# A change to a kernel

A Trainium2 kernel in Tile. Each change is traced through the code before it is run; then its result is given, and at the end why.

## The inputs

From the reference program:

~~~python
kernel_name = 'mk_seq_postln_d2_jaxref_r4_2a3e0e'
~~~

The reference program's inputs, by name, type and shape:

~~~text
L0_attn_x: float32 [8, 512, 256]
L0_attn_Wq: float32 [256, 256]
L0_attn_Wk: float32 [256, 256]
L0_attn_Wv: float32 [256, 256]
L0_attn_Wo: float32 [256, 256]
L0_ffn_w_red: float32 [256, 16]
L0_ffn_wg: float32 [8, 16]
L0_ffn_W1: float32 [8, 256, 512]
L0_ffn_b1: float32 [8, 512]
L0_ffn_W2: float32 [8, 512, 256]
L0_ffn_b2: float32 [8, 256]
L1_attn_qkv_w: float32 [256, 768]
L1_attn_qkv_b: float32 [768]
L1_attn_rq_w: float32 [256, 64]
L1_attn_rq_b: float32 [64]
L1_attn_rkv_w: float32 [256, 128]
L1_attn_rkv_b: float32 [128]
L1_attn_rout_w: float32 [64, 256]
L1_attn_rout_b: float32 [256]
L1_attn_out_w: float32 [256, 256]
L1_attn_out_b: float32 [256]
L1_attn_gl_w: float32 [16, 1]
L1_attn_gr_w: float32 [16, 1]
L1_ffn_ln_g: float32 [256]
L1_ffn_ln_b: float32 [256]
L1_ffn_bn_g: float32 [256]
L1_ffn_bn_b: float32 [256]
L1_ffn_bn_mean: float32 [256]
L1_ffn_bn_var: float32 [256]
L1_ffn_Wr: float32 [256, 8]
L1_ffn_br: float32 [8]
L1_ffn_W_down: float32 [8, 256, 64]
L1_ffn_b_down: float32 [8, 64]
L1_ffn_W_up: float32 [8, 64, 256]
L1_ffn_b_up: float32 [8, 256]
~~~

## The kernel

This version passes the check below. Parts that the changes do not touch are left out, as marked.

~~~python
from contextlib import ExitStack
import numpy as np
import concourse.bass as bass
import concourse.tile as tile
from concourse import mybir
from concourse.masks import make_identity
from concourse._compat import with_exitstack
F32 = mybir.dt.float32
BF16 = mybir.dt.bfloat16
I32 = mybir.dt.int32
AF = mybir.ActivationFunctionType
ALU = mybir.AluOpType
AX = mybir.AxisListType
PSUM = bass.MemoryType.PSUM
P = 128
S = 512
NT = S // P
D = 256
NC = D // P
HD = 16
E = 8
HID = 512
NHC = HID // P
B = 8
T = B * S
NSLOT = T // P + E - 1
LD = 64
NLAT = 64
LH = 4
FH = 64
EPS = 1e-5
BIG = 1.0e30
QSCALE = 0.25
SHIFT = 40.0
ORDERED = {
# ... lines 36 to 41 left out
def postln_d2_kernel(ctx: ExitStack, tc: tile.TileContext, a, out):
# ... lines 43 to 45 left out
    const = ctx.enter_context(tc.tile_pool(name="const", bufs=1))
    wts = ctx.enter_context(tc.tile_pool(name="wts", bufs=1))
    tok = ctx.enter_context(tc.tile_pool(name="tok", bufs=4))
    feat = ctx.enter_context(tc.tile_pool(name="feat", bufs=4))
    tmp = ctx.enter_context(tc.tile_pool(name="tmp", bufs=4))
    ppool = ctx.enter_context(tc.tile_pool(name="ppool", bufs=4))
    qkp = ctx.enter_context(tc.tile_pool(name="qkp", bufs=3))
    evp = ctx.enter_context(tc.tile_pool(name="evp", bufs=1))
    junkp = ctx.enter_context(tc.tile_pool(name="junkp", bufs=1))
    dram = ctx.enter_context(tc.tile_pool(name="dram", bufs=2, space=bass.MemoryType.DRAM))
    small = ctx.enter_context(tc.tile_pool(name="small", bufs=2))
    ps_a = ctx.enter_context(tc.tile_pool(name="ps_a", bufs=3, space=PSUM))
    ps_v = ctx.enter_context(tc.tile_pool(name="ps_v", bufs=1, space=PSUM))
    ps_f = ctx.enter_context(tc.tile_pool(name="ps_f", bufs=1, space=PSUM))
    def pair_a():
        return ps_a.tile([P, 2, S], F32, tag="a", name="pair_a")
    def bank_v():
        return ps_v.tile([P, S], F32, tag="v", name="bank_v")
    def bank_f():
        return ps_f.tile([P, S], F32, tag="f", name="bank_f")
    def load(shape, src, name, eng=None, pool=wts):
        t = pool.tile(shape, F32, tag=name, name=name)
        (eng or nc.sync).dma_start(t, src)
        return t
    def rows(ap):
        return ap.rearrange("(c p) n -> p c n", p=P)
    def column(ap):
        return ap.rearrange("(c p) -> p c", p=P)
    def spread(ap, n):
        return ap.unsqueeze(0).to_broadcast([P, n])
    def tokens(ap):
        return ap.rearrange("(t p) d -> p t d", p=P)
    ident = const.tile([P, P], F32, tag="ident", name="ident")
    make_identity(nc, ident)
    def load_x(b):
        t = tok.tile([P, NT, D], F32, tag="k", name="x_sb")
        nc.sync.dma_start(t, tokens(a["x"][b]))
        return t
    x_next = load_x(0)
    wqkv0 = wts.tile([P, NC, 3 * D], F32, tag="wqkv", name="wqkv0")
    wq0, wk0, wv0 = (wqkv0[:, :, i * D : (i + 1) * D] for i in range(3))
    nc.sync.dma_start(wq0, rows(a["wqT"]))
    nc.scalar.dma_start(wk0, rows(a["wkT"]))
    rot = load([P, P], a["c_rot"], "rot")
    cos = load([P, S], a["c_cos"], "cos", nc.scalar)
    sin = load([P, S], a["c_sin"], "sin")
    nc.scalar.dma_start(wv0, rows(a["wvT"]))
    pm = load([P, 4], a["c_pm"], "pm")
    maskc = load([P, P], a["c_maskc"], "maskc", nc.scalar)
    wo0 = load([P, NC, D], rows(a["woT"]), "wo")
    wred = load([P, NC, HD], rows(a["w_red"]), "wred", nc.scalar)
    wg = load([E, HD], a["wg"], "wg")
    iota8 = load([P, E], a["c_iota8"], "iota8", nc.scalar)
    iotap = load([P, 1], a["c_iotap"], "iotap")
    b1c = load([P, NHC, E], a["b1T"], "b1c")
    tri = load([P, P], a["c_tri"], "tri")
    iotae = load([P, E], a["c_iotae"], "iotae", nc.scalar)
    iotam = load([P, T // P], a["c_iotam"], "iotam")
    cum = load([P, E, E], a["c_cum"], "cum", nc.scalar)
    tid = load([P, B * NT], a["c_tid"], "tid")
    wdown = a["W_down"].rearrange("e d h -> (e d) h")
    bdown = a["b_down"].rearrange("e (h u) -> (e h) u", u=1)
    wup = a["W_up"].rearrange("e h d -> (e h) d")
    bup = a["b_up"]
    identb = const.tile([P, P], BF16, tag="identb", name="identb")
    nc.vector.tensor_copy(identb, ident)
    maskb = const.tile([P, P], BF16, tag="maskb", name="maskb")
    nc.vector.tensor_copy(maskb, maskc)
    neghalf = const.tile([P, 1], F32, tag="neghalf", name="neghalf")
    nc.gpsimd.memset(neghalf, -0.5)
    vps = []
    for i in range(2):
        vp = const.tile([P, NT, D // HD, 2 * HD], F32, tag=f"vp{i}", name=f"vp{i}")
        nc.gpsimd.memset(vp, 1.0)
        vps.append(vp)
    mxs = []
    for g in range(2):
        mx = const.tile([P, NT, 4, 2 * HD], F32, tag=f"mx{g}", name=f"mx{g}")
# ... lines 124 to 126 left out
    zero = const.tile([32, 64], F32, tag="zero", name="zero")
    nc.gpsimd.memset(zero, 0.0)
    den_d, rec_d = [], []
    for i in range(2):
        den_d.append(dram.tile([2, 4, S], F32, tag=f"den{i}", name=f"den{i}", bufs=1))
        rec = dram.tile([2, 4, 2, S], F32, tag=f"rec{i}", name=f"rec{i}", bufs=1)
        for par in range(2):
# ... lines 134 to 137 left out
    ones = const.tile([P, P], F32, tag="ones", name="ones")
    nc.gpsimd.memset(ones, 1.0)
    oh = const.tile([P, B, NT, E], F32, tag="oh", name="oh")
    score = const.tile([P, B, NT], F32, tag="score", name="score")
    place = const.tile([P, B, NT], F32, tag="place", name="place")
    run = const.tile([P, E], F32, tag="run", name="run")
    nc.vector.tensor_copy(run, iotae)
    ys = dram.tile([NSLOT * P, D], F32, tag="ys", name="ys", bufs=1)
    x1d = dram.tile([T + 1, D], F32, tag="x1d", name="x1d", bufs=1)
    nc.sync.dma_start(x1d[T:, :].rearrange("r (h k) -> (r h) k", k=64), zero[0:4, :])
    order = dram.tile([E * T, 1], F32, tag="order", name="order", bufs=1)
    free = tmp.tile([P, S], F32, tag="t", name="free")
    nc.gpsimd.memset(free, float(T))
    nc.sync.dma_start(order.rearrange("(p k) u -> p (k u)", p=P), free[:, 0 : E * T // P])
    def rsqrt_eps(dst, src, n):
        nc.gpsimd.tensor_scalar(dst, src, EPS, 1.0, ALU.add, ALU.mult)
        nc.gpsimd.tensor_tensor(dst, dst, neghalf.to_broadcast([P, n]), ALU.pow)
    wgsq = small.tile([E, HD], F32, tag="wgsq", name="wgsq")
    nc.vector.tensor_tensor(wgsq, wg, wg, ALU.mult)
    wgn = small.tile([E, 1], F32, tag="wgn", name="wgn")
    nc.vector.tensor_reduce(wgn, wgsq, AX.X, ALU.add)
    half = small.tile([E, 1], F32, tag="half", name="half")
# ... lines 160 to 166 left out
    wgT = const.tile([HD, E], F32, tag="wgT", name="wgT")
# ... lines 168 to 171 left out
    turn = [0]
    def later(units, fn):
        waiting.append([units, fn])
    def step(gen):
        try:
            debt[0] -= next(gen)
            return True
        except StopIteration:
            queue.remove(gen)
            return False
    def other(share):
        for w in list(waiting):
            w[0] -= 1
            if w[0] <= 0:
                waiting.remove(w)
                w[1]()
        debt[0] = min(debt[0] + share, 2.0 * share)
        while queue and debt[0] > 0:
            turn[0] ^= 1
            step(queue[turn[0] % min(2, len(queue))])
    def finish(gen):
        while gen in queue:
            step(gen)
    def drain():
        while waiting or queue:
            while waiting:
                waiting.pop(0)[1]()
            if queue:
                step(queue[0])
        debt[0] = 0.0
    def to_features(src, dst):
        for c in range(NC):
            pt = bank_f()
            for t in range(NT):
                nc.tensor.transpose(
                    pt[:, t * P : (t + 1) * P], src[:, t, c * P : (c + 1) * P], ident
                )
            nc.scalar.copy(dst[:, c, :], pt)
            yield 0.8
    def project_T(dst_ps, w, col, xT, m=P):
        for kc in range(NC):
            nc.tensor.matmul(
                dst_ps, w[:, kc, col : col + m], xT[:, kc, :],
                start=(kc == 0), stop=(kc == NC - 1),
            )
    def layernorm(dst, src):
        mv = small.tile([P, NT, 2], F32, tag="mv", name="mv")
        for t in range(NT):
            st = small.tile([P, 6], F32, tag="st", name="st", bufs=4)
            nc.vector.bn_stats(st, src[:, t, :])
            nc.vector.bn_aggr(mv[:, t, :], st)
            if t == 1:
                yield 0.2
        rs = small.tile([P, NT], F32, tag="rs", name="rs")
        rsqrt_eps(rs, mv[:, :, 1], NT)
        nm = small.tile([P, NT], F32, tag="nm", name="nm")
        nc.gpsimd.tensor_tensor(nm, mv[:, :, 0], rs, ALU.mult)
        nc.gpsimd.tensor_scalar(nm, nm, -1.0, 1.0, ALU.mult, ALU.mult)
        yield 0.2
        for t in range(NT):
            nc.scalar.activation(
                dst[:, t, :], src[:, t, :], AF.Identity, bias=nm[:, t : t + 1],
                scale=rs[:, t : t + 1],
            )
            if t == 1:
                yield 0.2
    def values(vp, w, col, xT, bias):
        for tt in range(NT // 2):
            ps = bank_f()
            for i in range(2):
                t = 2 * tt + i
                for kc in range(NC):
                    nc.tensor.matmul(
                        ps[:, i * D : (i + 1) * D], xT[:, kc, t * P : (t + 1) * P],
                        w[:, kc, col : col + D], start=(kc == 0), stop=(kc == NC - 1),
                    )
            sv = ps.rearrange("p (t g u d) -> p t g u d", t=2, u=2, d=HD)
            dv = vp[:, 2 * tt : 2 * tt + 2].rearrange("p t (g u) d -> p t g u d", u=2)
            for u in range(2):
                dst, src = dv[:, :, :, u, u * HD : (u + 1) * HD], sv[:, :, :, u, :]
                if bias is None:
                    nc.scalar.copy(dst, src)
                else:
                    bv = bias.rearrange("p (g u d) -> p g u d", u=2, d=HD)[:, :, u, :]
                    nc.vector.tensor_tensor(
                        dst, src, bv.unsqueeze(1).to_broadcast([P, 2, D // HD // 2, HD]), ALU.add
                    )
            yield 1.8
    def scores_max(lay, seq, g, unit):
        c, par = g // 2, g % 2
        qk, mx = seq["qk"][c], mxs[par]
        col = HD * (1 - par)
        pairs = [pair_a() for _ in range(2)]
        at = 0
        for qt in unit:
            k0, nk = lay["keys"][qt]
            for s in range(4):
                st = slice(32 * s, 32 * s + 32)
                nc.tensor.matmul(
                    pairs[s // 2][:, s % 2, at : at + nk], qk[st, 0, par, qt * P : (qt + 1) * P],
                    qk[st, 1, par, k0 : k0 + nk], start=True, stop=not lay["causal"],
                    skip_group_check=True,
                )
            at += nk
        if lay["causal"]:
            at = 0
            for qt in unit:
                nk = lay["keys"][qt][1]
                at += nk
                for s in range(4):
                    nc.tensor.matmul(
                        pairs[s // 2][:, s % 2, at - P : at], identb, maskb, start=False,
                        stop=True, skip_group_check=True,
                    )
        at = 0
        for qt in unit:
            nk = lay["keys"][qt][1]
            for u in range(2):
                if lay["causal"]:
                    nc.vector.tensor_reduce(
                        mx[:, qt, 2 * u : 2 * u + 2, col], pairs[u][:, :, at : at + nk],
                        AX.X, ALU.max,
                    )
                    continue
                for j in range(2):
                    junk = junkp.tile([P, 2 * P], F32, tag="junk", name="junk")
                    nc.vector.tensor_tensor_reduce(
                        out=junk[:, 0:nk], in0=pairs[u][:, j, at : at + nk],
                        in1=maskw if nk > P else maskw0, scale=1.0, scalar=-3.0e38,
                        op0=ALU.add, op1=ALU.max,
                        accum_out=mx[:, qt, 2 * u + j, col : col + 1],
                    )
            at += nk
    def take_max(seq, g):
        c, par = g // 2, g % 2
        mt = bank_f()
        for qt in range(NT):
            nc.tensor.transpose(
                mt[:, qt * P : (qt + 1) * P], mxs[par][:, qt].rearrange("p s r -> p (s r)"), ident
            )
        q = seq["qk"][c][:, 0, par, :]
        nc.vector.scalar_tensor_tensor(q, mt, -1.0, q, ALU.mult, ALU.add)
    def weights(lay, seq, g, unit):
        c, par = g // 2, g % 2
        qk = seq["qk"][c]
        pairs = [pair_a() for _ in range(2)]
        at = 0
        for kt in unit:
            q0, nq = lay["queries"][kt]
            for s in range(4):
                st = slice(32 * s, 32 * s + 32)
                nc.tensor.matmul(
                    pairs[s // 2][:, s % 2, at : at + nq], qk[st, 1, par, kt * P : (kt + 1) * P],
                    qk[st, 0, par, q0 : q0 + nq], start=True, stop=True, skip_group_check=True,
                )
            at += nq
        pts = []
        for u in range(2):
            pT = ppool.tile([P, 2, S], F32, tag="p", name="pT")
            nc.scalar.activation(pT[:, :, 0:at], pairs[u][:, :, 0:at], AF.Exp)
            pts.append(pT)
        for u in range(2):
            col = 0
            for kt in unit:
                nq = lay["queries"][kt][1]
                for i, (cq, ck, base) in enumerate(lay["select"]):
                    if i * P < nq:
                        seg = pts[u][:, :, col + i * P : col + (i + 1) * P]
                        nc.gpsimd.affine_select(
                            seg, seg, [[0, 2], [cq, P]], ALU.is_ge, 0.0, base=base,
                            channel_multiplier=ck,
                        )
                col += nq
        return pts
    def weighted(lay, seq, g, unit, pts, av):
        c, par = g // 2, g % 2
        at = 0
        for kt in unit:
            q0, nq = lay["queries"][kt]
            for s in range(4):
                nc.tensor.matmul(
                    av[32 * s : 32 * s + 32, q0 : q0 + nq],
                    seq["vp"][:, kt, 8 * c + 2 * s + par, :], pts[s // 2][:, s % 2, at : at + nq],
                    start=(kt == 0), stop=(kt == lay["last"]), skip_group_check=True,
                )
            at += nq
    def normalise(seq, c, ev):
        den, rec = den_d[c], rec_d[c]
        for par in range(2):
            nc.sync.dma_start(den[par], ev[16 * (1 - par) :: 32, par, :])
        dn = small.tile([64, 64], F32, tag="dn", name="dn")
        nc.sync.dma_start(dn, den.rearrange("p s (h k) -> (p s h) k", k=64))
        rc = evp.tile([P, 2, S], F32, tag="rc", name="rc")
        def reciprocals():
            nc.vector.tensor_scalar(dn, dn, 1e-30, None, ALU.max)
            nc.vector.reciprocal(dn, dn)
            for par in range(2):
                nc.sync.dma_start(
                    rec[par, :, par, :].rearrange("s (h k) -> s h k", k=64),
                    dn[32 * par : 32 * par + 32, :],
                )
                nc.sync.dma_start(
                    rc[:, par, :],
                    rec[par].rearrange("s z q -> (s z) q").unsqueeze(1).to_broadcast([8, 16, S]),
                )
            later(3, product)
        def product():
            nc.gpsimd.tensor_tensor(ev[:, 0, :], ev[:, 0, :], rc[:, 0, :], ALU.mult)
            nc.vector.tensor_tensor(ev[:, 1, :], ev[:, 1, :], rc[:, 1, :], ALU.mult)
            later(1, total)
        def total():
            nc.vector.tensor_tensor(seq["oT"][:, c, :], ev[:, 0, :], ev[:, 1, :], ALU.add)
            seq["done"] += 1
        later(3, reciprocals)
    def attention(lay, seqs, prepare, conclude, share):
        groups = [(b, g) for b in range(nb) for g in range(4)]
        def begin(b):
            seqs[b] = {"done": 0}
            gen = prepare(b, seqs[b])
            queue.append(gen)
            return gen
        nu = len(lay["k_units"])
        steps = [(n, k) for n in range(len(groups)) for k in range(nu)]
        ready = {0: begin(0)}
        def maxima(i):
            n, k = steps[i]
            b, g = groups[n]
            finish(ready[b])
            scores_max(lay, seqs[b], g, lay["q_units"][k])
        late = []
        def products():
            seq, g, unit, pts, av = late.pop()
            weighted(lay, seq, g, unit, pts, av)
            if unit is not lay["k_units"][-1]:
                return
            if g % 2 == 0:
                seq["ev"] = evp.tile([P, 2, S], F32, tag="ev", name="ev")
            nc.scalar.copy(seq["ev"][:, g % 2, :], av)
            if g % 2 == 1:
                normalise(seq, g // 2, seq["ev"])
        for i in range(nu + 1):
            maxima(i)
        take_max(seqs[0], 0)
        for i, (n, k) in enumerate(steps):
            b, g = groups[n]
            seq = seqs[b]
            if k == 0 and g == 0:
                if b + 1 < nb:
                    ready[b + 1] = begin(b + 1)
                if b > 0:
                    queue.append(conclude(b - 1, seqs[b - 1]))
                seq["oT"] = feat.tile([P, NC, S], F32, tag="f", name="oT")
            unit = lay["k_units"][k]
            pts = weights(lay, seq, g, unit)
            if i + nu + 1 < len(steps):
                maxima(i + nu + 1)
            other(share)
            if late:
                products()
            if k == 0:
                av = bank_v()
            late.append((seq, g, unit, pts, av))
            other(share)
            if k == nu - 1 and n + 1 < len(groups):
                take_max(seqs[groups[n + 1][0]], groups[n + 1][1])
            if lay["third"]:
                other(share)
        products()
        drain()
        queue.append(conclude(nb - 1, seqs[nb - 1]))
        drain()
# ... lines 443 to 455 left out
    def first_argmax(dl, oh, n):
        eq = small.tile([P, n, E], F32, tag="eq", name="eq")
        nc.vector.tensor_scalar(eq, dl, 0.0, None, ALU.is_equal)
        io = iota8.unsqueeze(1).to_broadcast([P, n, E])
        nc.vector.tensor_tensor(eq, eq, io, ALU.mult)
        mn = small.tile([P, n], F32, tag="mn", name="mn")
        nc.vector.tensor_reduce(mn, eq, AX.X, ALU.min)
        if oh is not None:
            nc.vector.tensor_tensor(oh, io, mn.unsqueeze(2).to_broadcast([P, n, E]), ALU.is_equal)
        return mn
    def indirect(out, out_index, in_, in_index):
        return nc.gpsimd.indirect_dma_start(
            out=out, in_=in_,
            out_offset=out_index if out_index is None else bass.IndirectOffsetOnAxis(ap=out_index, axis=0),
            in_offset=in_index if in_index is None else bass.IndirectOffsetOnAxis(ap=in_index, axis=0),
        )
    lay0 = {
        "causal": True, "last": 2, "third": False,
        "keys": [(0, (qt + 1) * P) for qt in range(NT)],
        "queries": [(kt * P, S - kt * P) for kt in range(NT)],
        "q_units": [(3,), (2, 0), (1,)], "k_units": [(0,), (1, 3), (2,)],
        "select": [(1, -1, 0)],
    }
    def layer0_prepare(b, seq):
        nonlocal x_next
        seq["x"] = x = x_next
        if b + 1 < nb:
            x_next = load_x(b + 1)
        xT = feat.tile([P, NC, S], F32, tag="f", name="xT")
        yield from to_features(x, xT)
        seq["qk"] = []
        for c in range(NC):
            qk = qkp.tile([P, 2, 2, S], F32, tag="qk", name="qk")
            seq["qk"].append(qk)
            for j, (w, scale) in enumerate(((wq0, QSCALE), (wk0, 1.0))):
                ps = bank_f()
                project_T(ps, w, c * P, xT)
                raw = tmp.tile([P, S], F32, tag="t", name="raw")
                nc.scalar.activation(raw, ps, AF.Copy, scale=scale)
                rc = tmp.tile([P, S], F32, tag="t", name="rcos")
                nc.gpsimd.tensor_tensor(rc, raw, cos, ALU.mult)
                yield 1.8
                rp = bank_f()
                nc.tensor.matmul(rp, rot, raw, start=True, stop=True)
                rs = tmp.tile([P, S], F32, tag="t", name="rsin")
                nc.vector.tensor_tensor(rs, rp, sin, ALU.mult)
                yield 0.9
                nc.vector.tensor_tensor(rs, rs, rc, ALU.add)
                for par in range(2):
                    if j == 0:
                        nc.gpsimd.tensor_scalar(
                            qk[:, j, par, :], rs, pm[:, par : par + 1], 1.0, ALU.mult, ALU.mult
                        )
                    else:
                        nc.gpsimd.tensor_scalar(
                            qk[:, j, par, :], rs, pm[:, par : par + 1], pm[:, 2 + par : 3 + par],
                            ALU.mult, ALU.add,
                        )
                yield 0.2
        seq["vp"] = vps[b % 2]
        yield from values(seq["vp"], wv0, 0, xT, None)
    def layer0_conclude(b, seq):
# ... lines 518 to 523 left out
        xT = feat.tile([P, NC, S], F32, tag="f", name="x1T")
# ... lines 525 to 527 left out
        xr_sb = tmp.tile([P, S], F32, tag="t", name="xr_sb")
# ... lines 529 to 537 left out
        mx = small.tile([P, NT], F32, tag="lmx", name="lmx")
        nc.vector.tensor_reduce(mx, lgv, AX.X, ALU.max)
        dl = small.tile([P, NT, E], F32, tag="dl", name="dl")
        nc.vector.tensor_tensor(dl, lgv, mx.unsqueeze(2).to_broadcast([P, NT, E]), ALU.subtract)
        ex = small.tile([P, NT, E], F32, tag="ex", name="ex")
# ... lines 543 to 545 left out
        den = small.tile([P, NT], F32, tag="rden", name="rden")
# ... lines 547 to 558 left out
        rank = small.tile([P, NT, E], F32, tag="rank", name="rank")
# ... lines 560 to 565 left out
        pi = small.tile([P, NT], I32, tag="pi", name="pi")
# ... lines 567 to 571 left out
        more = small.tile([P, E], F32, tag="more", name="more")
# ... lines 573 to 575 left out
    def layer0_slots(w1, w2):
        def one(shape, name, dt=F32):
            return const.tile(shape, dt, tag=name, name=name)
        def over(ap, n):
            return ap.unsqueeze(1).to_broadcast([P, n, E])
        b2b = qkp.tile([P, 2, 2, S], F32, tag="qk", name="b2b").rearrange("p a b (u d) -> p (a b u) d", d=D)
# ... lines 582 to 584 left out
        big = ppool.tile([P, 2, S], F32, tag="p", name="big")
        bigv = big.rearrange("p u k -> p (u k)")
# ... lines 587 to 610 left out
        listed = ppool.tile([P, 2, S], F32, tag="p", name="listed")
        indirect(listed[:, 0, 0:P], None, order.rearrange("(r k) u -> r (k u)", k=P), rowi)
        diag = tmp.tile([P, S], F32, tag="t", name="diag")
# ... lines 614 to 619 left out
        nc.tensor.transpose(lt[:, 0:P], listed[:, 0, 0:P], ident)
        ri = one([P, NSLOT], "ri", I32)
        nc.vector.tensor_copy(ri, lt[:, 0:NSLOT])
        xgs, hgs, pss = {}, {}, {}
        def fetch(j):
            xgs[j] = tmp.tile([P, S], F32, tag="t", name="xg")
            indirect(xgs[j][:, 0:D], None, x1d, ri[:, j : j + 1])
        for j in range(3):
            fetch(j)
        eq = one([P, NSLOT, E], "eqj")
        ejb = one([P, NSLOT], "ejb")
        nc.vector.tensor_scalar(ejb, ep[:, 0:NSLOT], -float(E), None, ALU.add)
        nc.vector.tensor_tensor(
            eq, ejb.unsqueeze(2).to_broadcast([P, NSLOT, E]), over(iota8, NSLOT), ALU.is_equal
        )
        prod = bigv[:, 0 : NSLOT * E].rearrange("p (j e) -> p j e", e=E)
        b1j = one([P, NSLOT, NHC], "b1j")
        for hc in range(NHC):
            nc.vector.tensor_tensor(prod, eq, over(b1c[:, hc, :], NSLOT), ALU.mult)
            nc.vector.tensor_reduce(b1j[:, :, hc], prod, AX.X, ALU.add)
        def gathered(j):
            pt = bank_v()
            for c in range(NC):
                nc.tensor.transpose(
                    pt[:, c * P : (c + 1) * P], xgs[j][:, c * P : (c + 1) * P], ident
                )
            nc.scalar.copy(xgs[j][:, D:S], pt[:, 0:D])
        def hidden(j):
            ps = pss[j] = pair_a()
            for kc in range(NC):
                nc.tensor.matmul(
                    ps[:, 0, :], xgs[j][:, D + kc * P : D + (kc + 1) * P],
                    w1[:, bass.ds(es[j], 1), kc, :].rearrange("p e h -> p (e h)"),
                    start=(kc == 0), stop=(kc == NC - 1),
                )
            hgs[j] = ppool.tile([P, 2, S], F32, tag="p", name="hg")
            nc.vector.tensor_copy(hgs[j][:, 0, :], ps[:, 0, :])
        def activated(j):
            h, g, ps = hgs[j][:, 0, :], hgs[j][:, 1, :], pss[j]
            for hc in range(NHC):
                nc.tensor.transpose(ps[:, 1, hc * P : (hc + 1) * P], h[:, hc * P : (hc + 1) * P], ident)
            for hc in range(NHC):
                nc.scalar.activation(
                    g[:, hc * P : (hc + 1) * P], ps[:, 1, hc * P : (hc + 1) * P], AF.Gelu,
                    bias=b1j[:, j, hc : hc + 1],
                )
        def outputs(j):
            g = hgs[j][:, 1, :]
            yp = bank_f()
            for hc in range(NHC):
                nc.tensor.matmul(
                    yp[:, 0:D], g[:, hc * P : (hc + 1) * P],
                    w2[:, hc, bass.ds(es[j], 1), :].rearrange("p e d -> p (e d)"),
                    start=(hc == 0), stop=(hc == NHC - 1),
                )
            y = tok.tile([P, NT, D], F32, tag="k", name="yj")[:, 0, :]
            nc.vector.tensor_tensor(
                y, yp[:, 0:D], b2b[:, bass.ds(es[j], 1), :].rearrange("p e d -> p (e d)"), ALU.add
            )
            nc.sync.dma_start(ys[j * P : (j + 1) * P, :], y)
        es = {}
        def expert(j):
            es[j] = nc.values_load(
                ei[0:1, j : j + 1],
                engines=[mybir.EngineType.PE, mybir.EngineType.DVE],
                min_val=0, max_val=E - 1,
            )
# ... lines 687 to 710 left out
    with tc.tile_pool(name="experts", bufs=1) as experts:
        w1 = experts.tile([P, E, NC, HID], F32, tag="w1", name="w1")
        w2 = experts.tile([P, NHC, E, D], F32, tag="w2", name="w2")
# ... lines 714 to 716 left out
        with tc.manual_schedule(engines=ORDERED):
            attention(lay0, {}, layer0_prepare, layer0_conclude, SHARE0)
            wqkv = load([P, NC, 3 * D], rows(a["qkv_w"]), "wqkv")
            wo1 = load([P, NC, D], rows(a["out_w"]), "wo")
            yi = layer0_slots(w1, w2)
    w1p = ctx.enter_context(tc.tile_pool(name="w1p", bufs=1))
    tok1 = ctx.enter_context(tc.tile_pool(name="tok1", bufs=5))
    rem1 = ctx.enter_context(tc.tile_pool(name="rem1", bufs=3))
    def load1(shape, src, name):
        return load(shape, src, name, pool=w1p)
    bqk = load1([P, 4], column(a["qkv_b"][0 : 2 * D]), "bqk")
    bvb = load1([P, D], spread(a["qkv_b"][2 * D : 3 * D], D), "bvb")
    maskw = load1([P, 2 * P], a["c_maskw"], "maskw")
    maskw0 = load1([P, P], a["c_maskw0"], "maskw0")
    rowm = load1([P, 2], a["c_rowm"], "rowm")
    rqw = load1([P, NC, LD], rows(a["rq_w"]), "rqw")
# ... lines 733 to 743 left out
    glr = w1p.tile([P, 2], F32, tag="glr", name="glr")
# ... lines 745 to 756 left out
    qsc = w1p.tile([P, 2], F32, tag="qsc", name="qsc")
    nc.vector.tensor_scalar(qsc, pm[:, 0:2], QSCALE, None, ALU.mult)
    qkb = w1p.tile([P, 2, NC, 2], F32, tag="qkb", name="qkb")
# ... lines 760 to 765 left out
    gl = w1p.tile([P, P], F32, tag="gl", name="gl")
    gr = w1p.tile([P, P], F32, tag="gr", name="gr")
    nc.vector.tensor_scalar(gl, hblk, glr[:, 0:1], None, ALU.mult)
    nc.vector.tensor_scalar(gr, hblk, glr[:, 1:2], None, ALU.mult)
    bna = w1p.tile([P, NC], F32, tag="bna", name="bna")
    rsqrt_eps(bna, bnv, NC)
    nc.vector.tensor_tensor(bna, bna, bng, ALU.mult)
    lay1 = {
        "causal": False, "last": NT - 1, "third": True,
        "keys": [(0, P)] + [((qt - 1) * P, 2 * P) for qt in range(1, NT)],
        "queries": [(kt * P, 2 * P) for kt in range(NT - 1)] + [((NT - 1) * P, P)],
        "q_units": [(1, 2), (3, 0)], "k_units": [(0, 1), (2, 3)],
        "select": [(1, -1, -1), (-P, P + 1, -1)],
    }
    def latent(xT, seq):
        pool = small.tile([P, NC, 2, NLAT], F32, tag="pool", name="pool", bufs=1)
        nc.vector.tensor_reduce(
            pool[:, :, 0, :], xT.rearrange("p c (l k) -> p c l k", k=S // NLAT), AX.X, ALU.add
        )
        nc.gpsimd.tensor_copy(pool[:, :, 1, :], pool[:, :, 0, :])
        ps = bank_f()
        project_T(ps[0:LD, :], rqw, 0, xT, LD)
        rq = tmp.tile([P, S], F32, tag="t", name="rq")
        nc.scalar.activation(rq[0:LD, :], ps[0:LD, :], AF.Identity, bias=rqb, scale=QSCALE)
        yield 1.8
        ps = bank_f()
        for kc in range(NC):
# ... lines 793 to 796 left out
        for kc in range(NC):
# ... lines 798 to 802 left out
        rk = small.tile([LD, NLAT], F32, tag="rk", name="rk", bufs=1)
        nc.scalar.activation(rk, ps[0:LD, 0:NLAT], AF.Identity, bias=rkb, scale=NLAT / S)
        rv = small.tile([P, LD], F32, tag="rv", name="rv", bufs=1)
        nc.vector.scalar_tensor_tensor(rv, ps[:, P : P + LD], NLAT / S, rvb, ALU.mult, ALU.add)
        kbd = small.tile([LD, LH, NLAT], F32, tag="kbd", name="kbd", bufs=1)
# ... lines 808 to 811 left out
        rvbd = small.tile([P, 2, LD], F32, tag="rvbd", name="rvbd", bufs=1)
# ... lines 813 to 817 left out
        for tt in range(NT // 2):
# ... lines 819 to 825 left out
            pl = tmp.tile([P, S], F32, tag="t", name="pl")
# ... lines 827 to 834 left out
            mx = small.tile([P, 2 * LH], F32, tag="mx", name="lat_mx", bufs=2)
# ... lines 836 to 842 left out
            den = small.tile([P, 2 * LH], F32, tag="den", name="lat_den", bufs=2)
            nc.vector.tensor_reduce(den, p8, AX.X, ALU.add)
            nc.vector.reciprocal(den, den)
            if tt == 0:
                nc.vector.tensor_scalar(den[:, 0:LH], den[:, 0:LH], rowm[:, 1:2], None, ALU.mult)
            nc.gpsimd.tensor_tensor(
                p8, p8, den.unsqueeze(2).to_broadcast([P, 2 * LH, NLAT]), ALU.mult
            )
            yield 0.1
        plT = feat.tile([P, 2, S], F32, tag="f", name="plT")
        for i in range(2):
            tp = bank_f()
            for t in range(NT):
                nc.tensor.transpose(
                    tp[:, t * P : (t + 1) * P],
                    pls[t // 2][:, (t % 2) * D + i * P : (t % 2) * D + (i + 1) * P], ident,
                )
            nc.scalar.copy(plT[:, i, :], tp)
            yield 0.8
        ps = bank_f()
# ... lines 863 to 866 left out
        lat = tmp.tile([P, S], F32, tag="t", name="lat")
        nc.scalar.copy(lat[0:LD, :], ps[0:LD, :])
        yield 1.8
        rem = seq["rem"] = rem1.tile([P, NC, S], F32, tag="rem", name="rem")
# ... lines 871 to 878 left out
    def layer1_fetch(b):
        x2 = tok1.tile([P, NT, D], F32, tag="k1", name="x2")
        nc.sync.dma_start(x2, tokens(x1d[b * S : (b + 1) * S, :]))
        yg = tok.tile([P, NT, D], F32, tag="k", name="yg")
        for t in range(NT):
            indirect(yg[:, t, :], None, ys, yi[:, b * NT + t : b * NT + t + 1])
        return x2, yg
    def layer1_prepare(b, seq):
# ... lines 887 to 899 left out
        xT = feat.tile([P, NC, S], F32, tag="f", name="x2T")
# ... lines 901 to 903 left out
        for c in range(NC):
            qk = qkp.tile([P, 2, 2, S], F32, tag="qk", name="qk")
# ... lines 906 to 920 left out
    def layer1_conclude(b, seq):
# ... lines 922 to 924 left out
        for c in range(NC):
# ... lines 926 to 928 left out
            g = tmp.tile([P, S], F32, tag="t", name="g")
# ... lines 930 to 933 left out
            nc.vector.tensor_tensor(oT[:, c, :], oT[:, c, :], g, ALU.mult)
            nc.gpsimd.tensor_tensor(oT[:, c, :], oT[:, c, :], rem[:, c, :], ALU.add)
            yield 0.1
        yield from project_residual(oT, wo1, x3)
        yield from layernorm(x3, x3)
        zn = tok.tile([P, NT, D], F32, tag="k", name="zn")
        yield from layernorm(zn, x3)
        zT = feat.tile([P, NC, S], F32, tag="f", name="zT")
        zs = small.tile([P, NC], F32, tag="zs", name="zs")
        for c in range(NC):
            pt = bank_f()
            for t in range(NT):
                nc.tensor.transpose(
                    pt[:, t * P : (t + 1) * P], zn[:, t, c * P : (c + 1) * P], ident
                )
            nc.scalar.activation(
# ... lines 950 to 956 left out
        zb = tmp.tile([P, S], F32, tag="t", name="zb")
# ... lines 958 to 962 left out
        for kc in range(NC):
# ... lines 964 to 967 left out
        l1 = small.tile([P, E], F32, tag="l1", name="l1")
        nc.vector.tensor_tensor(l1, lg[:, 0:E], br, ALU.add)
        yield 0.4
        mx = small.tile([P, 1], F32, tag="l1mx", name="l1mx")
# ... lines 972 to 974 left out
        fi = small.tile([P, 4], F32, tag="fi", name="fi")
# ... lines 976 to 979 left out
        ii = small.tile([P, 4], I32, tag="ii", name="ii")
        nc.vector.tensor_copy(ii, fi)
        wd = small.tile([P, NC, FH], F32, tag="wd", name="wd", bufs=1)
        for kc in range(NC):
            indirect(wd[:, kc, :], None, wdown, ii[:, kc : kc + 1])
        bd = small.tile([FH, 1], F32, tag="bd", name="bd", bufs=1)
        indirect(bd, None, bdown, ii[0:FH, 2:3])
        wu = small.tile([FH, D], F32, tag="wu", name="wu", bufs=1)
        indirect(wu, None, wup, ii[0:FH, 2:3])
        bu = small.tile([P, D], F32, tag="bu", name="bu", bufs=1)
        indirect(bu, None, bup, ii[:, 3:4])
        ex = small.tile([P, E], F32, tag="l1ex", name="l1ex")
        gate = small.tile([P, 1], F32, tag="gate", name="gate")
        nc.scalar.activation(ex, l1, AF.Exp, accum_out=gate)
# ... lines 994 to 996 left out
    def layer1_expert(b, x3, y, zT, wd, bd, wu, bu, gate):
        ps = bank_f()
        project_T(ps[0:FH, :], wd, 0, zT, FH)
        hT = tmp.tile([P, S], F32, tag="t", name="hT")
# ... lines 1001 to 1026 left out
def _constants():
    f = np.float32
    inv = (1.0 / np.power(f(10000.0), np.arange(0, HD, 2, dtype=f) / f(HD))).astype(f)
    ang = np.arange(S, dtype=f)[:, None] * inv[None, :]
    ang = np.tile(np.repeat(ang, 2, axis=1), (1, P // HD)).T
    rot = np.zeros((P, P), f)
    for i in range(0, P, 2):
        rot[i + 1, i] = -1.0
        rot[i, i + 1] = 1.0
    p = np.arange(P)
    maskc = np.where(p[None, :] > p[:, None], -BIG, 0.0)
    maskw = np.zeros((P, 2 * P), f)
    maskw[:, :P] = np.where((p[None, :] >= p[:, None]) & (p[None, :] >= 1), 0.0, -BIG)
    maskw[:, P:] = np.where(p[None, :] < p[:, None], 0.0, -BIG)
    maskw0 = maskw[:, P:].copy()
    maskw0[0, 0] = 0.0
    odd = p % 32 >= HD
    one = np.stack([(p % 32) // 2 == HD // 2, p % 32 < 2], axis=1).astype(f)
    pm = np.concatenate([np.stack([~odd, odd], axis=1).astype(f), one], axis=1)
    pos = np.arange(NT)[None, :] * P + p[:, None]
    maskl = np.where(np.arange(NLAT)[None, None, :] < (pos // (S // NLAT))[:, :, None], 0.0, -BIG)
# ... lines 1048 to 1069 left out
_NAMES = {
# ... lines 1071 to 1081 left out
_TRANSPOSED = {
    "wqT": "L0_attn_Wq", "wkT": "L0_attn_Wk", "wvT": "L0_attn_Wv", "woT": "L0_attn_Wo",
}
def kernel(**inputs):
# ... lines 1086 to 1095 left out
    for k, v in arrays.items():
        feed[f"in_{k}"] = v
        aps[k] = nc.dram_tensor(f"in_{k}", v.shape, mybir.dt.from_np(v.dtype), kind="ExternalInput").ap()
    out = nc.dram_tensor("out_0", arrays["x"].shape, F32, kind="ExternalOutput").ap()
# ... lines 1100 to 1104 left out
~~~

## The check

Each version is built for the chip and then run in the instruction-level simulator with its race detector on. The run must end, and the outputs must be finite and agree with the reference within bounds. A version can fail by a data race, a semaphore race, a deadlock, NaN or inf, wrong values, a read of memory that it has not written, or a refusal by the build. The simulator fills memory that was never written with NaN and refuses most reads of bytes that still belong to an earlier tile. Tile gives a tile its slot at its first write; tiles of one tag take their slots in the order in which the code first writes them, while other ready work may be reordered; a deadlock over slots is found when the kernel is built.

## Change 1, to the kernel above

~~~diff
--- before.py
+++ after.py
@@ -50,15 +50,15 @@
     tmp = ctx.enter_context(tc.tile_pool(name="tmp", bufs=4))
     ppool = ctx.enter_context(tc.tile_pool(name="ppool", bufs=4))
     qkp = ctx.enter_context(tc.tile_pool(name="qkp", bufs=3))
-    evp = ctx.enter_context(tc.tile_pool(name="evp", bufs=1))
+    evp = ctx.enter_context(tc.tile_pool(name="evp", bufs=2))
     junkp = ctx.enter_context(tc.tile_pool(name="junkp", bufs=1))
     dram = ctx.enter_context(tc.tile_pool(name="dram", bufs=2, space=bass.MemoryType.DRAM))
     small = ctx.enter_context(tc.tile_pool(name="small", bufs=2))
-    ps_a = ctx.enter_context(tc.tile_pool(name="ps_a", bufs=3, space=PSUM))
+    ps_a = ctx.enter_context(tc.tile_pool(name="ps_a", bufs=5, space=PSUM))
     ps_v = ctx.enter_context(tc.tile_pool(name="ps_v", bufs=1, space=PSUM))
-    ps_f = ctx.enter_context(tc.tile_pool(name="ps_f", bufs=1, space=PSUM))
-    def pair_a():
-        return ps_a.tile([P, 2, S], F32, tag="a", name="pair_a")
+    ps_f = ctx.enter_context(tc.tile_pool(name="ps_f", bufs=2, space=PSUM))
+    def bank_a():
+        return ps_a.tile([P, S], F32, tag="a", name="bank_a")
     def bank_v():
         return ps_v.tile([P, S], F32, tag="v", name="bank_v")
     def bank_f():
@@ -91,7 +91,7 @@
     sin = load([P, S], a["c_sin"], "sin")
     nc.scalar.dma_start(wv0, rows(a["wvT"]))
     pm = load([P, 4], a["c_pm"], "pm")
-    maskc = load([P, P], a["c_maskc"], "maskc", nc.scalar)
+    maskc = load([P, S], a["c_maskc"], "maskc", nc.scalar)
     wo0 = load([P, NC, D], rows(a["woT"]), "wo")
     wred = load([P, NC, HD], rows(a["w_red"]), "wred", nc.scalar)
     wg = load([E, HD], a["wg"], "wg")
@@ -107,10 +107,6 @@
     bdown = a["b_down"].rearrange("e (h u) -> (e h) u", u=1)
     wup = a["W_up"].rearrange("e h d -> (e h) d")
     bup = a["b_up"]
-    identb = const.tile([P, P], BF16, tag="identb", name="identb")
-    nc.vector.tensor_copy(identb, ident)
-    maskb = const.tile([P, P], BF16, tag="maskb", name="maskb")
-    nc.vector.tensor_copy(maskb, maskc)
     neghalf = const.tile([P, 1], F32, tag="neghalf", name="neghalf")
     nc.gpsimd.memset(neghalf, -0.5)
     vps = []
@@ -221,20 +217,20 @@
             nc.vector.bn_stats(st, src[:, t, :])
             nc.vector.bn_aggr(mv[:, t, :], st)
             if t == 1:
-                yield 0.2
+                yield 0.4
         rs = small.tile([P, NT], F32, tag="rs", name="rs")
         rsqrt_eps(rs, mv[:, :, 1], NT)
         nm = small.tile([P, NT], F32, tag="nm", name="nm")
         nc.gpsimd.tensor_tensor(nm, mv[:, :, 0], rs, ALU.mult)
         nc.gpsimd.tensor_scalar(nm, nm, -1.0, 1.0, ALU.mult, ALU.mult)
-        yield 0.2
+        yield 0.5
         for t in range(NT):
             nc.scalar.activation(
                 dst[:, t, :], src[:, t, :], AF.Identity, bias=nm[:, t : t + 1],
                 scale=rs[:, t : t + 1],
             )
-            if t == 1:
-                yield 0.2
+            if t % 2 == 1:
+                yield 0.4
     def values(vp, w, col, xT, bias):
         for tt in range(NT // 2):
             ps = bank_f()
@@ -257,50 +253,31 @@
                         dst, src, bv.unsqueeze(1).to_broadcast([P, 2, D // HD // 2, HD]), ALU.add
                     )
             yield 1.8
-    def scores_max(lay, seq, g, unit):
+    def scores_max(lay, seq, g, unit, u):
         c, par = g // 2, g % 2
         qk, mx = seq["qk"][c], mxs[par]
         col = HD * (1 - par)
-        pairs = [pair_a() for _ in range(2)]
+        banks = [bank_a() for _ in range(2)]
         at = 0
         for qt in unit:
             k0, nk = lay["keys"][qt]
-            for s in range(4):
-                st = slice(32 * s, 32 * s + 32)
+            for j in range(2):
+                st = slice(64 * u + 32 * j, 64 * u + 32 * j + 32)
                 nc.tensor.matmul(
-                    pairs[s // 2][:, s % 2, at : at + nk], qk[st, 0, par, qt * P : (qt + 1) * P],
-                    qk[st, 1, par, k0 : k0 + nk], start=True, stop=not lay["causal"],
-                    skip_group_check=True,
+                    banks[j][:, at : at + nk], qk[st, 0, par, qt * P : (qt + 1) * P],
+                    qk[st, 1, par, k0 : k0 + nk], start=True, stop=True, skip_group_check=True,
                 )
             at += nk
-        if lay["causal"]:
-            at = 0
-            for qt in unit:
-                nk = lay["keys"][qt][1]
-                at += nk
-                for s in range(4):
-                    nc.tensor.matmul(
-                        pairs[s // 2][:, s % 2, at - P : at], identb, maskb, start=False,
-                        stop=True, skip_group_check=True,
-                    )
         at = 0
         for qt in unit:
             nk = lay["keys"][qt][1]
-            for u in range(2):
-                if lay["causal"]:
-                    nc.vector.tensor_reduce(
-                        mx[:, qt, 2 * u : 2 * u + 2, col], pairs[u][:, :, at : at + nk],
-                        AX.X, ALU.max,
-                    )
-                    continue
-                for j in range(2):
-                    junk = junkp.tile([P, 2 * P], F32, tag="junk", name="junk")
-                    nc.vector.tensor_tensor_reduce(
-                        out=junk[:, 0:nk], in0=pairs[u][:, j, at : at + nk],
-                        in1=maskw if nk > P else maskw0, scale=1.0, scalar=-3.0e38,
-                        op0=ALU.add, op1=ALU.max,
-                        accum_out=mx[:, qt, 2 * u + j, col : col + 1],
-                    )
+            for j in range(2):
+                junk = junkp.tile([P, S], F32, tag="junk", name="junk")
+                nc.vector.tensor_tensor_reduce(
+                    out=junk[:, 0:nk], in0=banks[j][:, at : at + nk], in1=lay["mask"](nk),
+                    scale=1.0, scalar=-3.0e38, op0=ALU.add, op1=ALU.max,
+                    accum_out=mx[:, qt, 2 * u + j, col : col + 1],
+                )
             at += nk
     def take_max(seq, g):
         c, par = g // 2, g % 2
@@ -314,34 +291,25 @@
     def weights(lay, seq, g, unit):
         c, par = g // 2, g % 2
         qk = seq["qk"][c]
-        pairs = [pair_a() for _ in range(2)]
+        banks = [bank_a() for _ in range(4)]
         at = 0
         for kt in unit:
             q0, nq = lay["queries"][kt]
             for s in range(4):
                 st = slice(32 * s, 32 * s + 32)
                 nc.tensor.matmul(
-                    pairs[s // 2][:, s % 2, at : at + nq], qk[st, 1, par, kt * P : (kt + 1) * P],
+                    banks[s][:, at : at + nq], qk[st, 1, par, kt * P : (kt + 1) * P],
                     qk[st, 0, par, q0 : q0 + nq], start=True, stop=True, skip_group_check=True,
                 )
             at += nq
-        pts = []
-        for u in range(2):
-            pT = ppool.tile([P, 2, S], F32, tag="p", name="pT")
-            nc.scalar.activation(pT[:, :, 0:at], pairs[u][:, :, 0:at], AF.Exp)
-            pts.append(pT)
-        for u in range(2):
-            col = 0
-            for kt in unit:
-                nq = lay["queries"][kt][1]
-                for i, (cq, ck, base) in enumerate(lay["select"]):
-                    if i * P < nq:
-                        seg = pts[u][:, :, col + i * P : col + (i + 1) * P]
-                        nc.gpsimd.affine_select(
-                            seg, seg, [[0, 2], [cq, P]], ALU.is_ge, 0.0, base=base,
-                            channel_multiplier=ck,
-                        )
-                col += nq
+        pts = [ppool.tile([P, 2, S], F32, tag="p", name="pT") for _ in range(2)]
+        for s in range(4):
+            nc.scalar.activation(pts[s // 2][:, s % 2, 0:at], banks[s][:, 0:at], AF.Exp)
+        for pT in pts:
+            for view, pattern, base, ck in lay["select"](unit, pT):
+                nc.gpsimd.affine_select(
+                    view, view, pattern, ALU.is_ge, 0.0, base=base, channel_multiplier=ck
+                )
         return pts
     def weighted(lay, seq, g, unit, pts, av):
         c, par = g // 2, g % 2
@@ -374,7 +342,7 @@
                     rc[:, par, :],
                     rec[par].rearrange("s z q -> (s z) q").unsqueeze(1).to_broadcast([8, 16, S]),
                 )
-            later(3, product)
+            later(4, product)
         def product():
             nc.gpsimd.tensor_tensor(ev[:, 0, :], ev[:, 0, :], rc[:, 0, :], ALU.mult)
             nc.vector.tensor_tensor(ev[:, 1, :], ev[:, 1, :], rc[:, 1, :], ALU.mult)
@@ -382,7 +350,7 @@
         def total():
             nc.vector.tensor_tensor(seq["oT"][:, c, :], ev[:, 0, :], ev[:, 1, :], ALU.add)
             seq["done"] += 1
-        later(3, reciprocals)
+        later(5, reciprocals)
     def attention(lay, seqs, prepare, conclude, share):
         groups = [(b, g) for b in range(nb) for g in range(4)]
         def begin(b):
@@ -397,7 +365,9 @@
             n, k = steps[i]
             b, g = groups[n]
             finish(ready[b])
-            scores_max(lay, seqs[b], g, lay["q_units"][k])
+            for u in range(2):
+                scores_max(lay, seqs[b], g, lay["q_units"][k], u)
+                yield
         late = []
         def products():
             seq, g, unit, pts, av = late.pop()
@@ -410,7 +380,8 @@
             if g % 2 == 1:
                 normalise(seq, g // 2, seq["ev"])
         for i in range(nu + 1):
-            maxima(i)
+            for _ in maxima(i):
+                pass
         take_max(seqs[0], 0)
         for i, (n, k) in enumerate(steps):
             b, g = groups[n]
@@ -423,11 +394,12 @@
                 seq["oT"] = feat.tile([P, NC, S], F32, tag="f", name="oT")
             unit = lay["k_units"][k]
             pts = weights(lay, seq, g, unit)
-            if i + nu + 1 < len(steps):
-                maxima(i + nu + 1)
             other(share)
+            ahead = maxima(i + nu + 1) if i + nu + 1 < len(steps) else iter(())
+            next(ahead, None)
             if late:
                 products()
+            next(ahead, None)
             if k == 0:
                 av = bank_v()
             late.append((seq, g, unit, pts, av))
@@ -470,11 +442,14 @@
             in_offset=in_index if in_index is None else bass.IndirectOffsetOnAxis(ap=in_index, axis=0),
         )
     lay0 = {
-        "causal": True, "last": 2, "third": False,
+        "last": 2, "third": False, "mask": lambda nk: maskc[:, S - nk :],
         "keys": [(0, (qt + 1) * P) for qt in range(NT)],
         "queries": [(kt * P, S - kt * P) for kt in range(NT)],
         "q_units": [(3,), (2, 0), (1,)], "k_units": [(0,), (1, 3), (2,)],
-        "select": [(1, -1, 0)],
+        "select": lambda unit, pT: [
+            (pT[:, :, at : at + P], [[0, 2], [1, P]], 0, -1)
+            for at in ((0, S - P) if len(unit) > 1 else (0,))
+        ],
     }
     def layer0_prepare(b, seq):
         nonlocal x_next
@@ -645,22 +620,22 @@
                 )
             nc.scalar.copy(xgs[j][:, D:S], pt[:, 0:D])
         def hidden(j):
-            ps = pss[j] = pair_a()
+            ps = pss[j] = [bank_a(), bank_a()]
             for kc in range(NC):
                 nc.tensor.matmul(
-                    ps[:, 0, :], xgs[j][:, D + kc * P : D + (kc + 1) * P],
+                    ps[0], xgs[j][:, D + kc * P : D + (kc + 1) * P],
                     w1[:, bass.ds(es[j], 1), kc, :].rearrange("p e h -> p (e h)"),
                     start=(kc == 0), stop=(kc == NC - 1),
                 )
             hgs[j] = ppool.tile([P, 2, S], F32, tag="p", name="hg")
-            nc.vector.tensor_copy(hgs[j][:, 0, :], ps[:, 0, :])
+            nc.vector.tensor_copy(hgs[j][:, 0, :], ps[0])
         def activated(j):
             h, g, ps = hgs[j][:, 0, :], hgs[j][:, 1, :], pss[j]
             for hc in range(NHC):
-                nc.tensor.transpose(ps[:, 1, hc * P : (hc + 1) * P], h[:, hc * P : (hc + 1) * P], ident)
+                nc.tensor.transpose(ps[1][:, hc * P : (hc + 1) * P], h[:, hc * P : (hc + 1) * P], ident)
             for hc in range(NHC):
                 nc.scalar.activation(
-                    g[:, hc * P : (hc + 1) * P], ps[:, 1, hc * P : (hc + 1) * P], AF.Gelu,
+                    g[:, hc * P : (hc + 1) * P], ps[1][:, hc * P : (hc + 1) * P], AF.Gelu,
                     bias=b1j[:, j, hc : hc + 1],
                 )
         def outputs(j):
@@ -721,6 +696,7 @@
             yi = layer0_slots(w1, w2)
     w1p = ctx.enter_context(tc.tile_pool(name="w1p", bufs=1))
     tok1 = ctx.enter_context(tc.tile_pool(name="tok1", bufs=5))
+    zt1 = ctx.enter_context(tc.tile_pool(name="zt1", bufs=2))
     rem1 = ctx.enter_context(tc.tile_pool(name="rem1", bufs=3))
     def load1(shape, src, name):
         return load(shape, src, name, pool=w1p)
@@ -770,12 +746,19 @@
     bna = w1p.tile([P, NC], F32, tag="bna", name="bna")
     rsqrt_eps(bna, bnv, NC)
     nc.vector.tensor_tensor(bna, bna, bng, ALU.mult)
+    def window(unit, pT):
+        v = pT.rearrange("p j (a w k) -> p j a w k", w=2, k=P)
+        n = sum(kt < NT - 1 for kt in unit)
+        return [
+            (v[:, :, :, 0, :], [[0, 2], [0, 2], [1, P]], -1, -1),
+            (v[:, :, 0:n, 1, :], [[0, 2], [0, n], [-P, P]], -1, P + 1),
+        ]
     lay1 = {
-        "causal": False, "last": NT - 1, "third": True,
+        "last": NT - 1, "third": True, "mask": lambda nk: maskw if nk > P else maskw0,
         "keys": [(0, P)] + [((qt - 1) * P, 2 * P) for qt in range(1, NT)],
         "queries": [(kt * P, 2 * P) for kt in range(NT - 1)] + [((NT - 1) * P, P)],
         "q_units": [(1, 2), (3, 0)], "k_units": [(0, 1), (2, 3)],
-        "select": [(1, -1, -1), (-P, P + 1, -1)],
+        "select": window,
     }
     def latent(xT, seq):
         pool = small.tile([P, NC, 2, NLAT], F32, tag="pool", name="pool", bufs=1)
@@ -849,7 +832,7 @@
                 p8, p8, den.unsqueeze(2).to_broadcast([P, 2 * LH, NLAT]), ALU.mult
             )
             yield 0.1
-        plT = feat.tile([P, 2, S], F32, tag="f", name="plT")
+        plT = rem1.tile([P, 2, S], F32, tag="plT", name="plT", bufs=1)
         for i in range(2):
             tp = bank_f()
             for t in range(NT):
@@ -938,7 +921,7 @@
         yield from layernorm(x3, x3)
         zn = tok.tile([P, NT, D], F32, tag="k", name="zn")
         yield from layernorm(zn, x3)
-        zT = feat.tile([P, NC, S], F32, tag="f", name="zT")
+        zT = zt1.tile([P, NC, S], F32, tag="z", name="zT")
         zs = small.tile([P, NC], F32, tag="zs", name="zs")
         for c in range(NC):
             pt = bank_f()
@@ -1034,7 +1017,8 @@
         rot[i + 1, i] = -1.0
         rot[i, i + 1] = 1.0
     p = np.arange(P)
-    maskc = np.where(p[None, :] > p[:, None], -BIG, 0.0)
+    maskc = np.zeros((P, S), f)
+    maskc[:, S - P :] = np.where(p[None, :] > p[:, None], -BIG, 0.0)
     maskw = np.zeros((P, 2 * P), f)
     maskw[:, :P] = np.where((p[None, :] >= p[:, None]) & (p[None, :] >= 1), 0.0, -BIG)
     maskw[:, P:] = np.where(p[None, :] < p[:, None], 0.0, -BIG)
~~~

### Trace

1. Diff, in order.
   - `evp` goes from 1 to 2 buffers (tags `ev`, `rc`).
   - `ps_a` becomes five one-bank tiles (`bank_a`), and `ps_f` gets 2 buffers.
   - `maskc` widens to [P, S]; `identb` and `maskb` go.
   - `layernorm` yields grow.
   - `scores_max` handles one `u` per call and adds the mask on VectorE; `junk` widens to [P, S].
   - `weights` takes four banks and a `select` function.
   - `later` delays become 5 and 4.
   - `maxima` becomes a generator.
   - `lay0` and `lay1` change form.
   - `hidden` and `activated` use two banks.
   - `zt1` is new (tag `z`), `plT` moves to `rem1`, and host `maskc` changes.

2. PSUM space. Before: 3·2 + 1 + 1 = 8 banks. After: 5 + 1 + 2 = 8 banks. Each tile is 512·4 = 2048 bytes, one bank. This fits exactly.

3. Bank rotation. Could four banks for `weights` plus two per score call deadlock over five slots? In a first step, `weights` takes 0-3. Scores for u=0 take 4 and 0, where bank 0 waits on the first Exp. Scores for u=1 take 1 and 2, and the next `weights` starts at 3. Every reuse waits for an Exp or a `tensor_tensor_reduce` issued earlier in the code. No wait points forward.

4. Row tiles. The Trainium skill's PSUM page warns that TensorE writes from different row tiles must not share a bank at the same time. In `weights` each s has `banks[s]`; in `scores_max` each j has `banks[j]`. A reused bank passes first through a reader that depends on its writer. The removed `identb` matmuls leave `start=True, stop=True` groups, each complete in itself.

5. Layer 0 mask. `maskc[:, S - nk :]` for nk = 128, 256, 384, 512 gives shape [P, nk] with the triangle in its last 128 columns, matching keys 0 to (qt+1)·128. The host array is f32 zeros with the triangle at columns 384-511. Units reach 512, 384+128 = 512, and 256 columns, all within a bank. `junk[:, 0:nk]` reaches 512, which its new width covers. One operand is PSUM and the other SBUF, which VectorE permits.

6. Generator. Does calling `next(ahead)` twice run both halves? The first call runs `finish` and u=0 and stops at the yield; the second runs u=1. The four `mx` columns 2u+j are therefore filled before `take_max`. At step (n, nu-1) the scores for (n+2, 0) write the `mxs` buffer of group n, whose `take_max` came one group earlier. In the preamble `for _ in maxima(i): pass` exhausts each one. No column is left unwritten.

7. `select`, layer 0. Unit (0,) selects at 0. Unit (1, 3) selects at 0 and 384, since kt=1 spans 384 columns. Unit (2,) selects at 0. Base 0 and multiplier -1 equal the old triple.

8. `window`. The old triples are (cq, ck, base) = (1, -1, -1) and (-P, P+1, -1). The new tuples give base -1, ck -1 and base -1, ck P+1, the same values. Unit (0, 1): w=0 covers 0-127 and 256-383; w=1 with n=2 covers 128-255 and 384-511. Unit (2, 3): at = 384, the first view ends at 383, and n=1 gives 128-255. Nothing beyond Exp's output is read.

9. Delays. A normalisation runs 5 + 4 + 1 = 10 calls of `other`. Two groups make 2·3·2 = 12 calls in layer 0 and 2·2·3 = 12 in layer 1, so `total` comes before the next `normalise`, and `drain` clears the remainder. `layer0_conclude`'s use of `done` is not printed.

10. Expert stage. `ps[0]` is first written in `hidden`, `ps[1]` in `activated`; slots are given at those writes, and `ps[0]` frees after the copy to `hgs[j]`. Five slots leave room. The call order is left out (687-710).

11. New layer 1 tiles. `zT` has tag `z` with two buffers, and `plT` has one, written and transposed inside `latent`. `zt1` and `rem1` open before those calls. Both relieve tag `f`.

12. SBUF while `experts` is open, bytes per partition.
    - `wts`: 6144 + 512 + 2·2048 + 32 + 2048 + 2048 + 128 + 64 + 32 + 32 + 128 + 512 + 32 + 128 + 256 + 128 = 16320.
    - `const`, printed only: ident 512, neghalf 32, vp 2·8192, mx 2·2048, zero 256, ones 512, oh 1024, score and place 256, run and wgT 64, ri 160, eqj 1248, ejb 160, b1j 640, total 25344.
    - `tok` 16384, `feat` 16384, `tmp` 8192, `ppool` 16384, `qkp` 24576, `evp` 2·2·4096 = 16384, `junkp` 2048, total 100352.
    - `small`, printed tags with their buffers: about 8672, of which roughly 6200 belongs to layer 1 tags.
    - `experts`: 2·32768 = 65536.
    - Sum: 16320 + 25344 + 100352 + 8672 + 65536 = 216224.

13. Limit. The Trainium skill's SBUF page gives 224 KiB active and about 208 KiB usable after the descriptor scratch. The sum is about 3,400 over, before unprinted `const` tiles such as `ei`.

14. Does the same count admit the passing kernel? Subtract 8192 for `evp`, 1024 for `junk` and 1536 for `maskc`, then add 512 for `identb` and `maskb`: 205984, inside by about 6,800. The growth of 10240 exceeds that margin. `small` and `const` are open throughout `experts`, and a tag's size is the maximum over all its tiles, so a pool's full reservation counts. One opening remains: if layer 1 tags of `small` were placed only after `experts` closes, the sum would be near 210000, leaving about 3000 for unprinted tiles.

15. Layer 1 space. 216224 - 65536 = 150688; `tok1` 20480, `zt1` 8192 and `rem1` 16384 bring 195744, leaving about 17,100 for `w1p`, which is not fully printed.

16. Weighing. Banks, masks, selects and generator order all hold on the printed lines. The doubtful place is the SBUF total with `experts` open, which on whole-pool accounting passes the limit. The forecast is a refusal by the build for lack of space; the alternative is a pass if late tags of `small` reuse the expert space.

Verdict before the run: the build refuses it (chance of passing: 45 in 100).

### Result

The version was refused by the build.

~~~text
ValueError: Not enough space for pool "experts" with 64 kb per partition, max_allocated=0 in MemoryType.SB. There was 59.78125 kb per partition left
  Pool allocated at kernel.py:686
  line 1085, in kernel: postln_d2_kernel(tc, aps, out)
~~~

## Trying a fix

Steps 12 to 14 found it: `experts` needs 64 kb, 59.78125 kb remain, so 4320 bytes are missing. `evp` doubled `rc` needlessly: `product` precedes the next `reciprocals`; `ev` needs two. One `rc` returns 4096; moving layer 1's `bu` from `small` to later-opened `rem1` returns 1024.

~~~diff
--- before.py
+++ after.py
@@ -330,5 +330,5 @@
         dn = small.tile([64, 64], F32, tag="dn", name="dn")
         nc.sync.dma_start(dn, den.rearrange("p s (h k) -> (p s h) k", k=64))
-        rc = evp.tile([P, 2, S], F32, tag="rc", name="rc")
+        rc = evp.tile([P, 2, S], F32, tag="rc", name="rc", bufs=1)
         def reciprocals():
             nc.vector.tensor_scalar(dn, dn, 1e-30, None, ALU.max)
@@ -970,5 +970,5 @@
         wu = small.tile([FH, D], F32, tag="wu", name="wu", bufs=1)
         indirect(wu, None, wup, ii[0:FH, 2:3])
-        bu = small.tile([P, D], F32, tag="bu", name="bu", bufs=1)
+        bu = rem1.tile([P, D], F32, tag="bu", name="bu", bufs=1)
         indirect(bu, None, bup, ii[:, 3:4])
         ex = small.tile([P, E], F32, tag="l1ex", name="l1ex")
~~~

The two edits return 5120 bytes against 4320 missing, if `small` is reserved whole. `rc` is read at call 9 after its `normalise`, and the next one is written at call 17, so one buffer adds no wait that points forward. In layer 1 moving `bu` is neutral and `rc` gives back 4096, but `w1p` is only partly printed and could still overflow. A hidden ordering fault is the other risk. Chance of passing: 77 in 100.

The patched version passed the check.

The run confirms that the space is now enough and that no race, deadlock or wrong value follows; the version was not run on a chip. Since `rc` alone leaves 224 bytes missing, moving `bu` out of `small` must have counted, and 800 bytes remain over. The patch cures the fault. It gives up only the second buffer of `rc`; `ev` keeps both of its buffers.

## Why change 1 failed

The rule comes from the message: a pool is refused when its bytes per partition exceed what the open pools leave. `small` counts there with its layer 1 tags, although they are written only after `experts` has closed.

Before the change the same pools left 61216 + 10240 = 71456 bytes against 65536, so 5920 bytes to spare protected these lines. PSUM stays at eight banks.

On a chip. The build refuses this version, so no program exists and nothing reaches a chip.

The trace in hindsight. Steps 12 to 14 decided it, and their printed sums recount: 216224 bytes, about 3,400 over the limit, growth 10240. The earlier spare was 5920, against the about 6,800 that step 14 drew from printed tiles. The roughly 900 bytes between are likely the unprinted tiles.

Step 3 is false in "In a first step, `weights` takes 0-3": the preamble's four `maxima` passes first take 4·2·2 = 16 `bank_a` tiles. Its finding does not depend on the numbers.

The runs speak against step 14's opening that late `small` tags might reuse the expert space. Steps 9, 10, 12 and 15 rested partly on left-out lines.

To carry over. When a change raises a pool's `bufs` or widens tiles, take the place where the pools that are open together take the most, add up the net growth over every tag it touches in those pools, bytes times buffers, and compare it with the bytes still free there.
